# A change to a kernel

A Trainium2 kernel in raw Bass. Each change is traced through the code before it is run; then its result is given, and at the end why.

## The inputs

From the reference program:

~~~python
kernel_name = 'mk_vit_tower_d1_tok_img512_r4_4118a8'
~~~

The reference program's inputs, by name, type and shape:

~~~text
x: float32 [64, 3, 176, 208]
L0_tok_W: float32 [128, 768]
L0_tok_b: float32 [128]
L0_tok_cls_token: float32 [1, 1, 128]
L0_tok_pos_emb: float32 [1, 144, 1]
L0_attn_Wq: float32 [128, 128]
L0_attn_Wk: float32 [128, 128]
L0_attn_Wv: float32 [128, 128]
L0_attn_Wb: float32 [8, 128]
L0_attn_mixing: float32 [8, 128]
L0_attn_Wd: float32 [128, 128]
L0_attn_bd: float32 [128]
L0_ffn_gate_w: float32 [16, 128]
L0_ffn_expert_bias: float32 [16]
L0_ffn_shared_gate_up: float32 [256, 128]
L0_ffn_shared_down: float32 [128, 128]
L0_ffn_expert_gate_up: float32 [16, 256, 128]
L0_ffn_expert_down: float32 [16, 128, 128]
~~~

## The kernel

This version passes the check below. Parts that the changes do not touch are left out, as marked.

~~~python
from contextlib import ExitStack
import concourse.bass as bass
from concourse import mybir
F32 = mybir.dt.float32
F32R = mybir.dt.float32r
I32 = mybir.dt.int32
ALU = mybir.AluOpType
ACT = mybir.ActivationFunctionType
AX = mybir.AxisListType
D = 128
B = 64
NP = 143
L = NP + 1
T = B * L
PK = 6
IMG_LOAD = 2
H = 8
DH = D // H
PAIR = 2 * L
PAIRS = B // 2
HL = H * L
QT = HL // 128
SC = L // 2
TC = 512
TILES = T // TC
E = 16
NE = E + 1
TOPK = 3
EPS = 1e-5
LOWEST = -3.0e38
XN = 4
XC = 384
XT = XN * XC
XSTEPS = T // XT
def after(eng, sem, n):
    if not isinstance(n, int) or n > 0:
        eng.wait_ge(sem, n)
def norm_stage(nc, name, resid, xn, centre, mean_col, select, eye, eps, loads=()):
    N = 3
    Q = N * TC // 128
    STEPS = TILES // N
    with ExitStack() as ctx:
        def sb(what, shape, dt=F32):
            return ctx.enter_context(nc.sbuf_tensor(f"{name}_{what}", shape, dt))
        def sem(what):
            return ctx.enter_context(nc.semaphore(f"{name}_{what}"))
# ... lines 47 to 50 left out
        inv = sb("inv", [128, 128])
        inv_rows = sb("inv_rows", [128, 128])
        cen_ps = ctx.enter_context(nc.psum_tensor(f"{name}_cen_ps", [D, N, TC], F32))
        inv_ps = ctx.enter_context(nc.psum_tensor(f"{name}_inv_ps", [D, N, TC], F32))
        var_ps = ctx.enter_context(nc.psum_tensor(f"{name}_var_ps", [128, 512], F32))
        turn_ps = ctx.enter_context(nc.psum_tensor(f"{name}_turn_ps", [128, 512], F32))
        x_high, x_split, centred, squared = sem("x_high"), sem("x_split"), sem("centred"), sem("squared")
        var_ready, std_ready, inv_ready = sem("var_ready"), sem("std_ready"), sem("inv_ready")
        loaded = sem("loaded")
        turned, rows_ready, spread, normed = sem("turned"), sem("rows_ready"), sem("spread"), sem("normed")
        block = ctx.enter_context(nc.Block())
        def steps(eng, step):
            for i in range(2):
                step(i, i, False)
            with eng.Fori(1, STEPS // 2 - 1) as i:
                step(i * 2, 0, False)
                step(i * 2 + 1, 1, False)
            for i in range(STEPS - 2, STEPS):
                step(i, i % 2, i == STEPS - 1)
        @block.tensor
        def _(pe):
            def centring(i, k):
                pe.wait_ge(x_split, i * N + k + 1)
                after(pe, squared, (i - 1) * N + k + 1)
                pe.matmul(cen_ps[:, k, :], centre[:, :], x_hi[:, k, :], start=True, stop=False)
                pe.matmul(cen_ps[:, k, :], centre[:, :], x_lo[:, k, :], start=False, stop=True).then_inc(centred, 1)
            def step(i, par, last):
                after(pe, std_ready, i)
                for k in range(N):
                    pe.wait_ge(squared, i * N + k + 1)
                    for q in range(4 * k, 4 * k + 4):
                        mm = pe.matmul(var_ps[:, q:q + 1], sq[:, k, bass.ts(q % 4, 128)], mean_col[:, :],
                                       start=True, stop=True, skip_group_check=True)
                mm.then_inc(var_ready, 1)
                if not last:
                    centring(i + 1, 0)
                    centring(i + 1, 1)
                pe.wait_ge(inv_ready, i + 1)
                pe.transpose(turn_ps[:, 0:128], inv[:, :], eye[:, :]).then_inc(turned, 1)
                if not last:
                    centring(i + 1, 2)
                pe.wait_ge(rows_ready, i + 1)
                for k in range(N):
                    after(pe, normed, (i - 1) * N + k + 1)
                    for q in range(4 * k, 4 * k + 4):
                        mm = pe.matmul(inv_ps[:, k, bass.ts(q % 4, 128)], select[:, q, :], inv_rows[:, :],
                                       start=True, stop=True, skip_group_check=True)
                    mm.then_inc(spread, 1)
            for k in range(N):
                centring(0, k)
            steps(pe, step)
        @block.scalar
        def _(act):
            def step(i, par, last):
                for k in range(N):
                    act.wait_ge(centred, i * N + k + 1)
                    after(act, var_ready, i)
                    act.activation(sq[:, k, :], cen_ps[:, k, :], ACT.Square)
                    after(act, normed, (i - 2) * N + k + 1)
                    act.activation(cen[:, par, k, :], cen_ps[:, k, :], ACT.Copy).then_inc(squared, 1)
                act.wait_ge(var_ready, i + 1)
                after(act, inv_ready, i)
                act.activation(std[:, :], var_ps[:, 0:Q], ACT.Sqrt, bias=eps[:, 0:1]).then_inc(std_ready, 1)
            steps(act, step)
        @block.sync
        def _(sp):
            for dst, src in loads:
                sp.dma_start(dst, src).then_inc(loaded, 16)
            if loads:
                sp.wait_ge(loaded, 16 * len(loads))
        @block.gpsimd
        def _(pool):
            def low_parts(i):
                for k in range(N):
                    pool.wait_ge(x_high, i * N + k + 1)
                    pool.tensor_tensor(x_lo[:, k, :], resid[:, bass.ds(i * (N * TC) + k * TC, TC)],
                                       x_hi[:, k, :].bitcast(F32), ALU.subtract).then_inc(x_split, 1)
            low_parts(0)
            with pool.Fori(1, STEPS) as i:
                low_parts(i)
        @block.vector
        def _(dve):
            def high_parts(i):
                for k in range(N):
                    after(dve, centred, (i - 1) * N + k + 1)
                    dve.tensor_scalar(x_hi[:, k, :], resid[:, bass.ds(i * (N * TC) + k * TC, TC)], 1.0, None,
                                      ALU.mult).then_inc(x_high, 1)
            def step(i, par, last):
                dve.wait_ge(std_ready, i + 1)
                after(dve, turned, i)
                dve.reciprocal(inv[:, 0:Q], std[:, :]).then_inc(inv_ready, 1)
                dve.wait_ge(turned, i + 1)
                after(dve, spread, i * N)
                dve.tensor_copy(inv_rows[:, :], turn_ps[:, 0:128]).then_inc(rows_ready, 1)
                if not isinstance(i, int) or i < STEPS - 2:
                    high_parts(i + 2)
                for k in range(N):
                    dve.wait_ge(spread, i * N + k + 1)
                    dve.tensor_tensor(xn[:, bass.ds(i * (N * TC) + k * TC, TC)], cen[:, par, k, :],
                                      inv_ps[:, k, :], ALU.mult).then_inc(normed, 1)
            dve.memset(inv[:, Q:128], 0.0)
            high_parts(0)
            high_parts(1)
            steps(dve, step)
def tower(nc, xp, w_tok, cols, pos, wq, wk, wv_t, wd_t, gate_t, ebias, egu_t, ed_t, ident, centring, powers, out):
    LC = IMG_LOAD * NP
    outer = ExitStack()
    with outer:
        def sb(name, shape, dt=F32):
            return outer.enter_context(nc.sbuf_tensor(name, shape, dt))
        resid = sb("resid", [D, T])
        xn = sb("xn", [D, T])
        gu_hi = sb("gu_hi", [D, NE, 2 * D], F32R)
        gu_lo = sb("gu_lo", [D, NE, 2 * D], F32R)
        b_hi = sb("b_hi", [D, H, D], F32R)
        b_lo = sb("b_lo", [D, H, D], F32R)
        centre = sb("centre", [D, D], F32R)
        select = sb("select", [D, 12, D])
        mean_col = sb("mean_col", [D, 1])
        ones = sb("ones", [D, D])
        eps = sb("eps", [D, 1])
        eye = sb("eye", [D, D])
        wv_sb = sb("wv_sb", [D, D])
        wd_sb = sb("wd_sb", [D, D])
        gw_sb = sb("gw_sb", [D, E])
        eb_sb = sb("eb_sb", [128, E])
# ... lines 177 to 180 left out
        gates_dram = nc.dram_tensor("gates_dram", (XSTEPS, E, XT), F32, kind="Internal").ap()
        with ExitStack() as ctx:
            def sb2(name, shape, dt=F32):
                return ctx.enter_context(nc.sbuf_tensor(name, shape, dt))
            def sem(name):
                return ctx.enter_context(nc.semaphore(name))
# ... lines 187 to 193 left out
            emb_ps = ctx.enter_context(nc.psum_tensor("emb_ps", [D, 4, 512], F32))
            b_ps = ctx.enter_context(nc.psum_tensor("b_ps", [D, 2, 512], F32))
# ... lines 196 to 208 left out
            LOADS = B // IMG_LOAD
            @block.sync
            def _(sp):
                sp.dma_start(wt_sb[:, :, :], w_tok.rearrange("k p d -> p k d")).then_inc(wt_in, 16)
                sp.dma_start(col_sb[:, :], cols).then_inc(pos_in, 16)
                sp.dma_start(posb[:, :], pos.partition_broadcast(D)).then_inc(pos_in, 16)
                def load(i):
                    for s in range(4):
                        after(sp, mm_done, (i - 1) * 4 + s + 1)
                        sp.dma_start(patches[:, s, :, :],
                                     xp[bass.ds(i * 4 + s, 1)].rearrange("o p k n -> (o p) k n")).then_inc(load_in[s], 16)
                load(0)
                with sp.Fori(1, LOADS // 4) as i:
                    load(i)
            @block.scalar
            def _(act):
                act.dma_start(wq_sb[:, :], wq).then_inc(attn_in, 16)
                act.dma_start(wk_sb[:, :], wk).then_inc(attn_in, 16)
                act.dma_start(wv_sb[:, :], wv_t).then_inc(rest_in, 16)
                act.dma_start(wd_sb[:, :], wd_t).then_inc(rest_in, 16)
                act.dma_start(gw_sb[:, :], gate_t).then_inc(rest_in, 16)
                act.dma_start(eye[:, :], ident).then_inc(rest_in, 16)
                act.dma_start(centre_raw[:, :], centring).then_inc(rest_in, 16)
                act.dma_start(eb_sb[:, :], ebias.partition_broadcast(128)).then_inc(rest_in, 16)
                act.dma_start(pow_sb[:, :], powers).then_inc(rest_in, 16)
                for h in range(0, H, 4):
                    act.wait_ge(b_ready, h // 4 + 1)
                    act.activation(b_hi[:, h:h + 4, :], b_ps[:, h // 4, :].rearrange("p (a b) -> p a b", a=4),
                                   ACT.Copy).then_inc(b_high, 1)
                act.wait_ge(rest_in, 16 * 7)
                act.activation(centre[:, :], centre_raw[:, :], ACT.Copy)
                for q in range(12):
                    act.activation(select[:, q, :], eye[:, q:q + 1].broadcast_to([D, D]), ACT.Copy)
            @block.gpsimd
            def _(pool):
                pool.memset(mean_col[:, :], 1.0 / D)
                pool.memset(ones[:, :], 1.0)
                pool.memset(eps[:, :], EPS)
            @block.tensor
            def _(pe):
                for h in range(H):
                    pe.wait_ge(wkm_ready, h + 1)
                    mm = pe.matmul(b_ps[:, h // 4, bass.ts(h % 4, D)], wq_sb[:, :], wkm[:, h, :],
                                   start=True, stop=True, skip_group_check=True)
                    if h % 4 == 3:
                        mm.then_inc(b_ready, 1)
                pe.wait_ge(wt_in, 16)
                def step(i):
                    for s in range(4):
                        pe.wait_ge(load_in[s], i * 16 + 16)
                        after(pe, stored, (i - 1) * 4 + s + 1)
                        for k in range(PK):
                            mm = pe.matmul(emb_ps[:, s, 0:LC], wt_sb[:, k, :], patches[:, s, k, :],
                                           start=(k == 0), stop=(k == PK - 1))
                        mm.then_inc(mm_done, 1)
                step(0)
                with pe.Fori(1, LOADS // 4) as i:
                    step(i)
# ... lines 267 to 290 left out
        with ExitStack() as ctx:
            def sb3(name, shape, dt=F32):
                return ctx.enter_context(nc.sbuf_tensor(name, shape, dt))
            def sem(name):
                return ctx.enter_context(nc.semaphore(name))
# ... lines 296 to 306 left out
            ps = ctx.enter_context(nc.psum_tensor("attn_ps", [128, 8, 512], F32))
# ... lines 308 to 328 left out
            ORDER = [("s", 0, 0), ("s", 0, 1), ("s", 0, 2), ("y", 0), ("s", 1, 0), ("y", 1), ("y", 2), ("s", 1, 1),
# ... lines 330 to 332 left out
            Y_BY_VECTOR = [0, 1, 2, 3, 4, 6]
            ADD_AT = (0, 1)
            INVERT_AFTER = [("t", 0, 1), ("t", 0, 3)]
            T_BY_VECTOR = [(0, 0), (0, 1), (0, 3), (0, 5), (1, 1), (1, 3), (1, 5)]
# ... lines 337 to 356 left out
            def _(pool):
                def one_round(j, par):
                    if has(j, 0, PAIRS - 2):
                        low_part(j + 1)
                    if has(j, 0, PAIRS - 1):
                        for m in range(2):
                            pool.wait_ge(inv_ready, j * 2 + m + 1)
                            pool.tensor_tensor(probs[:, par, m, :, :], probs[:, par, m, :, :],
                                               inv_sum[:, par, m, :].unsqueeze(2).broadcast_to([128, QT, L]),
                                               ALU.mult).then_inc(probs_ready, 1)
                def low_part(j):
                    pool.wait_ge(x_high, j + 1)
                    pool.tensor_tensor(x_lo[:, :], x_st[:, :], x_hi[:, :].bitcast(F32),
                                       ALU.subtract).then_inc(split_done, 1)
                low_part(0)
                rounds(pool, one_round)
# ... lines 373 to 488 left out
            def _(dve):
                def copy_x(j):
                    src = xn[:, bass.ds(j * PAIR, PAIR)]
                    dve.tensor_scalar(x_st[:, :], src, 1.0, None, ALU.mult)
                    dve.tensor_scalar(x_hi[:, :], src, 1.0, None, ALU.mult).then_inc(x_high, 1)
                def store_v(j, par):
                    values = ps[0:SC, 6, :].rearrange("s (q j o c) -> s q j o c", q=4, j=4, o=2)
# ... lines 496 to 498 left out
                def add_output(j):
                    dve.wait_ge(o_ready, j + 1)
                    cols_ = resid[:, bass.ds(j * PAIR, PAIR)]
                    dve.scalar_tensor_tensor(cols_, ps[:, 7, 0:PAIR], col_sb[:, 2:3], cols_,
                                             ALU.add, ALU.add).then_inc(added, 1)
                def invert(j, par, m):
                    dve.wait_ge(exp_done, j * 2 + m + 1)
                    dve.reciprocal(inv_sum[:, par, m, :], row_sum[:, par, m, :]).then_inc(inv_ready, 1)
                def one_round(j, par):
                    if has(j, 0, PAIRS - 1):
# ... lines 509 to 514 left out
                    for what, *arg in ORDER:
                        if what == "s" and has(j, 0, PAIRS - 1):
# ... lines 517 to 520 left out
                            dve.tensor_reduce(neg_max[:, par, m, 3 * g:3 * g + 3],
                                              ps[:, 3 * m + g, 0:3 * L].rearrange("p (a l) -> p a l", a=3),
                                              AX.X, ALU.max, negate=True).then_inc(max_ready, 1)
                        store(dve, j, par, True, what, *arg)
                        if (what, *arg) in INVERT_AFTER and has(j, 0, PAIRS - 1):
# ... lines 526 to 534 left out
        down_hi = sb("down_hi", [D, NE, D], F32R)
        down_lo = sb("down_lo", [D, NE, D], F32R)
        raw = ExitStack()
        gu_raw = raw.enter_context(nc.sbuf_tensor("gu_raw", [D, NE, 2 * D], F32))
        down_raw = raw.enter_context(nc.sbuf_tensor("down_raw", [D, NE, D], F32))
        norm_stage(nc, "norm2", resid, xn, centre, mean_col, select, eye, eps,
                   [(gu_raw[:, :, :], egu_t), (down_raw[:, :, :], ed_t)])
        with ExitStack() as ctx:
            def sb4(name, shape, dt=F32):
                return ctx.enter_context(nc.sbuf_tensor(name, shape, dt))
            def sem(name):
                return ctx.enter_context(nc.semaphore(name))
            N = 3
            Q = N * TC // 128
            W = E + 8
            note = sb4("note", [D, 1])
            x_copy = sb4("x_copy", [D, N, TC])
# ... lines 552 to 557 left out
            counts = sb4("counts", [1, XSTEPS * Q * E])
            taken = sb4("taken", [1, XSTEPS, E])
# ... lines 560 to 567 left out
            tok_ps = ctx.enter_context(nc.psum_tensor("tok_ps", [128, 512], F32))
            gate_ps = ctx.enter_context(nc.psum_tensor("gate_ps", [E, N, TC], F32))
            count_ps = ctx.enter_context(nc.psum_tensor("count_ps", [128, 512], F32))
            count_ready = sem("count_ready")
            weights_high = sem("weights_high")
            x_copied = sem("x_copied")
            x_used = sem("x_used")
            aff_ready = sem("aff_ready")
            dve_step = sem("dve_step")
            gate_ready = sem("gate_ready")
            gate_turned = sem("gate_turned")
            gate_stored = sem("gate_stored")
            gate_out = sem("gate_out")
            counted = sem("counted")
            flagged = sem("flagged")
            block = ctx.enter_context(nc.Block())
            STEPS = TILES // N
            @block.tensor
            def _(pe):
                def logits(i):
                    after(pe, aff_ready, i)
                    for k in range(N):
                        pe.wait_ge(x_copied, i * N + k + 1)
                        for j in range(4):
                            mm = pe.matmul(tok_ps[:, bass.ts(4 * k + j, E)], x_copy[:, k, bass.ts(j, 128)], gw_sb[:, :],
                                           start=True, stop=True, skip_group_check=True)
                        mm.then_inc(x_used, 1)
                def turn_gates(i):
                    pe.wait_ge(gate_ready, i + 1)
                    pe.matmul(count_ps[0:1, 0:Q * E], ones[:, 0:1], chosen[:, :, :].rearrange("p q e -> p (q e)"),
                              start=True, stop=True).then_inc(count_ready, 1)
                    for k in range(N):
                        after(pe, gate_stored, (i - 1) * N + k + 1)
                        for j in range(4):
                            mm = pe.transpose(gate_ps[:, k, bass.ts(j, 128)], gate[:, 4 * k + j, :], eye[:, :])
                        mm.then_inc(gate_turned, 1)
                logits(0)
                logits(1)
                turn_gates(0)
                with pe.Fori(1, STEPS - 1) as i:
                    logits(i + 1)
                    turn_gates(i)
                turn_gates(STEPS - 1)
            @block.scalar
            def _(act):
                def affinities(i):
                    act.wait_ge(x_used, i * N + N)
                    after(act, gate_ready, i)
                    act.activation(aff[:, :, :], tok_ps[:, 0:Q * E].rearrange("p (q e) -> p q e", e=E),
                                   ACT.Sigmoid).then_inc(aff_ready, 1)
                def store_gates(i):
                    after(act, gate_out, i * 16)
                    for k in range(N):
                        act.wait_ge(gate_turned, i * N + k + 1)
                        act.activation(gate_t_sb[:, k, :], gate_ps[:, k, :], ACT.Identity).then_inc(gate_stored, 1)
                def copy_x(i):
                    after(act, x_used, i * N)
                    act.activation(note[:, :], eps[:, :], ACT.Copy)
                    for k in range(N):
                        act.activation(x_copy[:, k, :], xn[:, bass.ds(i * (N * TC) + k * TC, TC)],
                                       ACT.Copy).then_inc(x_copied, 1)
                copy_x(0)
                affinities(0)
                copy_x(1)
                affinities(1)
                copy_x(2)
                store_gates(0)
                with act.Fori(1, STEPS - 2) as i:
                    affinities(i + 1)
                    copy_x(i + 2)
                    store_gates(i)
                affinities(STEPS - 1)
                store_gates(STEPS - 2)
                store_gates(STEPS - 1)
            @block.gpsimd
            def _(pool):
                for e in range(NE):
                    pool.wait_ge(weights_high, e + 1)
                    pool.tensor_tensor(gu_lo[:, e, :], gu_raw[:, e, :], gu_hi[:, e, :].bitcast(F32), ALU.subtract)
                    pool.tensor_tensor(down_lo[:, e, :], down_raw[:, e, :], down_hi[:, e, :].bitcast(F32),
                                       ALU.subtract)
            @block.vector
            def _(dve):
                dve.memset(score[:, :, :], LOWEST)
                dve.memset(wanted[:, :, :], LOWEST).then_inc(dve_step, 1)
                for e in range(NE):
                    dve.tensor_scalar(gu_hi[:, e, :], gu_raw[:, e, :], 1.0, None, ALU.mult)
                    dve.tensor_scalar(down_hi[:, e, :], down_raw[:, e, :], 1.0, None,
                                      ALU.mult).then_inc(weights_high, 1)
                dve.wait_ge(dve_step, 1)
                CH = 8
                def keep_counts(i):
                    dve.wait_ge(count_ready, i + 1)
                    dve.tensor_scalar(counts[:, bass.ds(i * (Q * E), Q * E)],
                                      count_ps[0:1, 0:Q * E], 1.0, None, ALU.mult).then_inc(counted, 1)
                def step(i):
                    base = i * CH + 1
                    dve.wait_ge(aff_ready, i + 1)
                    dve.tensor_tensor(score[:, :, 0:E], aff[:, :, :],
                                      eb_sb[:, :].unsqueeze(1).broadcast_to([128, Q, E]), ALU.add).then_inc(dve_step, 1)
                    dve.wait_ge(dve_step, base + 1)
                    dve.memset(total_eps[:, :], 0.0)
                    for q in range(Q):
                        a = dve.max(top[:, q, :], score[:, q, 0:E])
                    a.then_inc(dve_step, 1)
                    dve.wait_ge(dve_step, base + 2)
                    dve.tensor_copy(wanted[:, :, 0:TOPK], top[:, :, 0:TOPK]).then_inc(dve_step, 1)
                    dve.wait_ge(dve_step, base + 3)
                    dve.memset(inv[:, :], 0.0)
                    for q in range(Q):
                        a = dve.match_replace(left[:, q, :], wanted[:, q, :], score[:, q, :], LOWEST)
                    a.then_inc(dve_step, 1)
                    if not isinstance(i, int) or i > 0:
                        keep_counts(i - 1)
                    dve.wait_ge(dve_step, base + 4)
                    dve.tensor_scalar(chosen[:, :, :], left[:, :, 0:E], LOWEST, None, ALU.is_le)
                    dve.scalar_tensor_tensor(picked[:, :, :], left[:, :, 0:E], LOWEST, aff[:, :, :],
                                             ALU.is_le, ALU.mult).then_inc(dve_step, 1)
                    dve.wait_ge(dve_step, base + 5)
                    dve.tensor_reduce(total[:, :], picked[:, :, :], AX.X, ALU.add).then_inc(dve_step, 1)
                    dve.wait_ge(dve_step, base + 6)
                    dve.tensor_scalar(total_eps[:, :], total[:, :], 1e-9, None, ALU.add).then_inc(dve_step, 1)
                    dve.wait_ge(dve_step, base + 7)
                    dve.reciprocal(inv[:, :], total_eps[:, :]).then_inc(dve_step, 1)
                    dve.wait_ge(dve_step, base + 8)
                    after(dve, gate_turned, i * N)
                    dve.tensor_tensor(gate[:, :, :], picked[:, :, :],
                                      inv[:, :].unsqueeze(2).broadcast_to([128, Q, E]), ALU.mult).then_inc(gate_ready, 1)
                step(0)
                with dve.Fori(1, STEPS) as i:
                    step(i)
                keep_counts(STEPS - 1)
                dve.wait_ge(counted, STEPS)
                dve.tensor_reduce(taken[:, :, :], counts[:, :].rearrange("o (s q e) -> o s e q", q=Q, e=E),
                                  AX.X, ALU.add).then_inc(flagged, 1)
                dve.wait_ge(flagged, 1)
                dve.scalar_tensor_tensor(bits[:, :, :], taken[:, :, :], 0.5,
                                         pow_sb[:, :].unsqueeze(1).broadcast_to([1, XSTEPS, E]),
                                         ALU.is_gt, ALU.mult).then_inc(flagged, 1)
                dve.wait_ge(flagged, 2)
                dve.tensor_reduce(bit_sum[:, :], bits[:, :, :], AX.X, ALU.add).then_inc(flagged, 1)
                dve.wait_ge(flagged, 3)
                dve.tensor_copy(active[:, :], bit_sum[:, :])
            @block.sync
            def _(sp):
                with sp.Fori(0, STEPS) as i:
                    sp.wait_ge(gate_stored, i * N + N)
                    sp.dma_start(gates_dram[bass.ds(i, 1)].rearrange("o e (k c) -> (o e) k c", k=N),
                                 gate_t_sb[:, :, :]).then_inc(gate_out, 16)
                sp.wait_ge(gate_out, STEPS * 16)
        raw.close()
        with ExitStack() as ctx:
            def sb5(name, shape, dt=F32):
                return ctx.enter_context(nc.sbuf_tensor(name, shape, dt))
            def sem(name):
                return ctx.enter_context(nc.semaphore(name))
# ... lines 724 to 734 left out
            g_ps = ctx.enter_context(nc.psum_tensor("g_ps", [D, 2, 512], F32))
            u_ps = ctx.enter_context(nc.psum_tensor("u_ps", [D, 2, 512], F32))
            acc_ps = ctx.enter_context(nc.psum_tensor("acc_ps", [D, XN, 512], F32))
# ... lines 738 to 753 left out
            block = ctx.enter_context(nc.Block())
            def over_steps(eng, eng_name, shared_unit, routed_unit, counters, closing=lambda i: None):
                used = eng.alloc_register(f"{eng_name}_used")
                def load_used(i):
# ... lines 758 to 790 left out
            def _(sp):
                routed = sp.alloc_register("sp_routed")
                buf = sp.alloc_register("sp_buf")
                sp.reg_mov(routed, 0)
                sp.reg_mov(buf, 0)
                def load_gates(i, e):
                    r, b = sp.snap(routed), sp.snap(buf)
                    sp.wait_ge(gates_free, r + 1)
                    for half in range(2):
                        part = bass.ts(half, XT // 2)
                        sp.wait_ge(gates_in[half], r * 16 + 16)
                        sp.dma_start(gates[:, bass.ds(b + half * (XT // 2), XT // 2)],
                                     gates_dram[bass.ds(i, 1), e - 1, part].partition_broadcast(D)
                                     ).then_inc(gates_in[half], 16)
                    sp.reg_sub(buf, XT, buf)
                over_steps(sp, "sp", lambda i: None, load_gates, [(routed, 0, 1)])
# ... lines 807 to 970 left out
def kernel(**inputs):
# ... lines 972 to 1000 left out
    for name, v in laid.items():
        arrays[name] = np.ascontiguousarray(v)
        args.append(nc.dram_tensor(name, arrays[name].shape, F32, kind="ExternalInput").ap())
    out = nc.dram_tensor("out", (D, T), F32, kind="ExternalOutput").ap()
# ... lines 1005 to 1008 left out
~~~

## The check

Each version is built for the chip and then run in the instruction-level simulator with its race detector on. The run must end, and the outputs must be finite and agree with the reference within bounds. A version can fail by a data race, a semaphore race, a deadlock, NaN or inf, wrong values, a read of memory that it has not written, or a refusal by the build. The simulator fills memory that was never written with NaN and refuses most reads of bytes that still belong to an earlier tile.

## Change 1, to the kernel above

~~~diff
--- before.py
+++ after.py
@@ -1,4 +1,5 @@
 from contextlib import ExitStack
+from types import SimpleNamespace
 import concourse.bass as bass
 from concourse import mybir
 F32 = mybir.dt.float32
@@ -35,7 +36,7 @@
 def after(eng, sem, n):
     if not isinstance(n, int) or n > 0:
         eng.wait_ge(sem, n)
-def norm_stage(nc, name, resid, xn, centre, mean_col, select, eye, eps, loads=()):
+def norm_stage(nc, name, resid, xn, centre, mean_col, select, eye, eps, beside=None):
     N = 3
     Q = N * TC // 128
     STEPS = TILES // N
@@ -53,11 +54,11 @@
         cen_ps = ctx.enter_context(nc.psum_tensor(f"{name}_cen_ps", [D, N, TC], F32))
         inv_ps = ctx.enter_context(nc.psum_tensor(f"{name}_inv_ps", [D, N, TC], F32))
         var_ps = ctx.enter_context(nc.psum_tensor(f"{name}_var_ps", [128, 512], F32))
-        turn_ps = ctx.enter_context(nc.psum_tensor(f"{name}_turn_ps", [128, 512], F32))
         x_high, x_split, centred, squared = sem("x_high"), sem("x_split"), sem("centred"), sem("squared")
         var_ready, std_ready, inv_ready = sem("var_ready"), sem("std_ready"), sem("inv_ready")
-        loaded = sem("loaded")
         turned, rows_ready, spread, normed = sem("turned"), sem("rows_ready"), sem("spread"), sem("normed")
+        if beside:
+            beside = beside(ctx, var_ps, normed)
         block = ctx.enter_context(nc.Block())
         def steps(eng, step):
             for i in range(2):
@@ -86,7 +87,9 @@
                     centring(i + 1, 0)
                     centring(i + 1, 1)
                 pe.wait_ge(inv_ready, i + 1)
-                pe.transpose(turn_ps[:, 0:128], inv[:, :], eye[:, :]).then_inc(turned, 1)
+                pe.transpose(var_ps[:, 128:256], inv[:, :], eye[:, :]).then_inc(turned, 1)
+                if beside:
+                    beside.pe(pe, i)
                 if not last:
                     centring(i + 1, 2)
                 pe.wait_ge(rows_ready, i + 1)
@@ -96,9 +99,16 @@
                         mm = pe.matmul(inv_ps[:, k, bass.ts(q % 4, 128)], select[:, q, :], inv_rows[:, :],
                                        start=True, stop=True, skip_group_check=True)
                     mm.then_inc(spread, 1)
+                    if beside:
+                        beside.pe_late(pe, i, k)
             for k in range(N):
                 centring(0, k)
             steps(pe, step)
+            if beside:
+                for i in (STEPS, STEPS + 1):
+                    beside.pe(pe, i)
+                    for k in range(N):
+                        beside.pe_late(pe, i, k)
         @block.scalar
         def _(act):
             def step(i, par, last):
@@ -111,13 +121,18 @@
                 act.wait_ge(var_ready, i + 1)
                 after(act, inv_ready, i)
                 act.activation(std[:, :], var_ps[:, 0:Q], ACT.Sqrt, bias=eps[:, 0:1]).then_inc(std_ready, 1)
+                if beside:
+                    beside.act(act, i)
+            if beside:
+                beside.act_start(act)
             steps(act, step)
-        @block.sync
-        def _(sp):
-            for dst, src in loads:
-                sp.dma_start(dst, src).then_inc(loaded, 16)
-            if loads:
-                sp.wait_ge(loaded, 16 * len(loads))
+            if beside:
+                for i in (STEPS, STEPS + 1):
+                    beside.act(act, i)
+        if beside:
+            @block.sync
+            def _(sp):
+                beside.sync(sp)
         @block.gpsimd
         def _(pool):
             def low_parts(i):
@@ -126,8 +141,12 @@
                     pool.tensor_tensor(x_lo[:, k, :], resid[:, bass.ds(i * (N * TC) + k * TC, TC)],
                                        x_hi[:, k, :].bitcast(F32), ALU.subtract).then_inc(x_split, 1)
             low_parts(0)
+            if beside:
+                beside.pool(pool, 0)
             with pool.Fori(1, STEPS) as i:
                 low_parts(i)
+                if beside:
+                    beside.pool(pool, i)
         @block.vector
         def _(dve):
             def high_parts(i):
@@ -136,22 +155,36 @@
                     dve.tensor_scalar(x_hi[:, k, :], resid[:, bass.ds(i * (N * TC) + k * TC, TC)], 1.0, None,
                                       ALU.mult).then_inc(x_high, 1)
             def step(i, par, last):
+                if beside:
+                    beside.dve_first(dve, i)
                 dve.wait_ge(std_ready, i + 1)
                 after(dve, turned, i)
                 dve.reciprocal(inv[:, 0:Q], std[:, :]).then_inc(inv_ready, 1)
                 dve.wait_ge(turned, i + 1)
                 after(dve, spread, i * N)
-                dve.tensor_copy(inv_rows[:, :], turn_ps[:, 0:128]).then_inc(rows_ready, 1)
+                dve.tensor_copy(inv_rows[:, :], var_ps[:, 128:256]).then_inc(rows_ready, 1)
                 if not isinstance(i, int) or i < STEPS - 2:
                     high_parts(i + 2)
+                if beside:
+                    beside.dve_second(dve, i)
                 for k in range(N):
                     dve.wait_ge(spread, i * N + k + 1)
                     dve.tensor_tensor(xn[:, bass.ds(i * (N * TC) + k * TC, TC)], cen[:, par, k, :],
                                       inv_ps[:, k, :], ALU.mult).then_inc(normed, 1)
+                if beside:
+                    beside.dve_last(dve, i)
             dve.memset(inv[:, Q:128], 0.0)
             high_parts(0)
             high_parts(1)
+            if beside:
+                beside.dve_start(dve)
             steps(dve, step)
+            if beside:
+                for i in (STEPS, STEPS + 1):
+                    beside.dve_first(dve, i)
+                    beside.dve_second(dve, i)
+                    beside.dve_last(dve, i)
+                beside.dve_end(dve)
 def tower(nc, xp, w_tok, cols, pos, wq, wk, wv_t, wd_t, gate_t, ebias, egu_t, ed_t, ident, centring, powers, out):
     LC = IMG_LOAD * NP
     outer = ExitStack()
@@ -537,9 +570,7 @@
         raw = ExitStack()
         gu_raw = raw.enter_context(nc.sbuf_tensor("gu_raw", [D, NE, 2 * D], F32))
         down_raw = raw.enter_context(nc.sbuf_tensor("down_raw", [D, NE, D], F32))
-        norm_stage(nc, "norm2", resid, xn, centre, mean_col, select, eye, eps,
-                   [(gu_raw[:, :, :], egu_t), (down_raw[:, :, :], ed_t)])
-        with ExitStack() as ctx:
+        def route(ctx, misc_ps, normed):
             def sb4(name, shape, dt=F32):
                 return ctx.enter_context(nc.sbuf_tensor(name, shape, dt))
             def sem(name):
@@ -547,16 +578,17 @@
             N = 3
             Q = N * TC // 128
             W = E + 8
+            STEPS = TILES // N
+            CH = 8
+            x_copy = sb4("x_copy", [D, N, TC])
             note = sb4("note", [D, 1])
-            x_copy = sb4("x_copy", [D, N, TC])
             aff = sb4("aff", [128, Q, E])
             score = sb4("score", [128, Q, W])
             top = sb4("top", [128, Q, 8])
             wanted = sb4("wanted", [128, Q, 8])
             left = sb4("left", [128, Q, W])
             chosen = sb4("chosen", [128, Q, E])
-            counts = sb4("counts", [1, XSTEPS * Q * E])
-            taken = sb4("taken", [1, XSTEPS, E])
+            counts = sb4("counts", [1, XSTEPS * E])
             bits = sb4("bits", [1, XSTEPS, E])
             bit_sum = sb4("bit_sum", [1, XSTEPS])
             picked = sb4("picked", [128, Q, E])
@@ -565,156 +597,147 @@
             inv = sb4("inv", [128, Q])
             gate = sb4("gate", [128, Q, E])
             gate_t_sb = sb4("gate_t_sb", [E, N, TC])
-            tok_ps = ctx.enter_context(nc.psum_tensor("tok_ps", [128, 512], F32))
-            gate_ps = ctx.enter_context(nc.psum_tensor("gate_ps", [E, N, TC], F32))
-            count_ps = ctx.enter_context(nc.psum_tensor("count_ps", [128, 512], F32))
-            count_ready = sem("count_ready")
-            weights_high = sem("weights_high")
+            gate_ps = ctx.enter_context(nc.psum_tensor("gate_ps", [E, TC], F32))
+            tok_ps = misc_ps[:, 256:256 + Q * E]
+            count_ps = misc_ps[0:1, 256 + Q * E:256 + Q * E + E]
+            raw_in = sem("raw_in")
+            weight_high = sem("weight_high")
             x_copied = sem("x_copied")
             x_used = sem("x_used")
             aff_ready = sem("aff_ready")
             dve_step = sem("dve_step")
             gate_ready = sem("gate_ready")
+            count_ready = sem("count_ready")
+            counted = sem("counted")
+            flagged = sem("flagged")
             gate_turned = sem("gate_turned")
             gate_stored = sem("gate_stored")
             gate_out = sem("gate_out")
-            counted = sem("counted")
-            flagged = sem("flagged")
-            block = ctx.enter_context(nc.Block())
-            STEPS = TILES // N
-            @block.tensor
-            def _(pe):
-                def logits(i):
-                    after(pe, aff_ready, i)
-                    for k in range(N):
-                        pe.wait_ge(x_copied, i * N + k + 1)
-                        for j in range(4):
-                            mm = pe.matmul(tok_ps[:, bass.ts(4 * k + j, E)], x_copy[:, k, bass.ts(j, 128)], gw_sb[:, :],
-                                           start=True, stop=True, skip_group_check=True)
-                        mm.then_inc(x_used, 1)
-                def turn_gates(i):
-                    pe.wait_ge(gate_ready, i + 1)
-                    pe.matmul(count_ps[0:1, 0:Q * E], ones[:, 0:1], chosen[:, :, :].rearrange("p q e -> p (q e)"),
-                              start=True, stop=True).then_inc(count_ready, 1)
-                    for k in range(N):
-                        after(pe, gate_stored, (i - 1) * N + k + 1)
-                        for j in range(4):
-                            mm = pe.transpose(gate_ps[:, k, bass.ts(j, 128)], gate[:, 4 * k + j, :], eye[:, :])
-                        mm.then_inc(gate_turned, 1)
-                logits(0)
-                logits(1)
-                turn_gates(0)
-                with pe.Fori(1, STEPS - 1) as i:
-                    logits(i + 1)
-                    turn_gates(i)
-                turn_gates(STEPS - 1)
-            @block.scalar
-            def _(act):
-                def affinities(i):
-                    act.wait_ge(x_used, i * N + N)
-                    after(act, gate_ready, i)
-                    act.activation(aff[:, :, :], tok_ps[:, 0:Q * E].rearrange("p (q e) -> p q e", e=E),
-                                   ACT.Sigmoid).then_inc(aff_ready, 1)
-                def store_gates(i):
-                    after(act, gate_out, i * 16)
-                    for k in range(N):
-                        act.wait_ge(gate_turned, i * N + k + 1)
-                        act.activation(gate_t_sb[:, k, :], gate_ps[:, k, :], ACT.Identity).then_inc(gate_stored, 1)
-                def copy_x(i):
-                    after(act, x_used, i * N)
+            def within(i, lo):
+                return not isinstance(i, int) or 0 <= i - lo < STEPS
+            def pe_logits(pe, i):
+                if not within(i, 1):
+                    return
+                after(pe, aff_ready, i - 1)
+                for k in range(N):
+                    pe.wait_ge(x_copied, (i - 1) * N + k + 1)
+                    for j in range(4):
+                        mm = pe.matmul(tok_ps[:, bass.ts(4 * k + j, E)], x_copy[:, k, bass.ts(j, 128)], gw_sb[:, :],
+                                       start=True, stop=True, skip_group_check=True)
+                    mm.then_inc(x_used, 1)
+            def pe_turn_gates(pe, i, k):
+                if not within(i, 2):
+                    return
+                if k == 0:
+                    pe.wait_ge(gate_ready, i - 1)
+                    for q in range(Q):
+                        mm = pe.matmul(count_ps, ones[:, 0:1], chosen[:, q, :], start=(q == 0), stop=(q == Q - 1),
+                                       skip_group_check=True)
+                    mm.then_inc(count_ready, 1)
+                pe.wait_ge(gate_stored, (i - 2) * N + k + 1)
+                for j in range(4):
+                    mm = pe.transpose(gate_ps[:, bass.ts(j, 128)], gate[:, 4 * k + j, :], eye[:, :])
+                mm.then_inc(gate_turned, 1)
+            def act_start(act):
+                act.activation(note[:, :], eps[:, :], ACT.Copy).then_inc(gate_stored, 1)
+            def act_step(act, i):
+                if within(i, 1):
+                    act.wait_ge(normed, i * N)
+                    after(act, x_used, (i - 1) * N)
                     act.activation(note[:, :], eps[:, :], ACT.Copy)
                     for k in range(N):
-                        act.activation(x_copy[:, k, :], xn[:, bass.ds(i * (N * TC) + k * TC, TC)],
+                        act.activation(x_copy[:, k, :], xn[:, bass.ds((i - 1) * (N * TC) + k * TC, TC)],
                                        ACT.Copy).then_inc(x_copied, 1)
-                copy_x(0)
-                affinities(0)
-                copy_x(1)
-                affinities(1)
-                copy_x(2)
-                store_gates(0)
-                with act.Fori(1, STEPS - 2) as i:
-                    affinities(i + 1)
-                    copy_x(i + 2)
-                    store_gates(i)
-                affinities(STEPS - 1)
-                store_gates(STEPS - 2)
-                store_gates(STEPS - 1)
-            @block.gpsimd
-            def _(pool):
-                for e in range(NE):
-                    pool.wait_ge(weights_high, e + 1)
-                    pool.tensor_tensor(gu_lo[:, e, :], gu_raw[:, e, :], gu_hi[:, e, :].bitcast(F32), ALU.subtract)
-                    pool.tensor_tensor(down_lo[:, e, :], down_raw[:, e, :], down_hi[:, e, :].bitcast(F32),
-                                       ALU.subtract)
-            @block.vector
-            def _(dve):
+                    act.wait_ge(x_used, i * N)
+                    after(act, gate_ready, i - 1)
+                    act.activation(aff[:, :, :], tok_ps.rearrange("p (q e) -> p q e", e=E),
+                                   ACT.Sigmoid).then_inc(aff_ready, 1)
+                if within(i, 2):
+                    act.wait_ge(gate_out, (i - 1) * 16)
+                    for k in range(N):
+                        act.wait_ge(gate_turned, (i - 2) * N + k + 1)
+                        act.activation(gate_t_sb[:, k, :], gate_ps[:, :], ACT.Identity).then_inc(gate_stored, 1)
+            def pool_step(pool, i):
+                if isinstance(i, int):
+                    pool.memset(note[:, :], 0.0)
+                    pool.memset(total_eps[:, :], 0.0).then_inc(gate_out, 16)
+                    pool.wait_ge(raw_in, 32)
+                for m in range(2 if isinstance(i, int) else 3):
+                    e = m if isinstance(i, int) else i * 3 - 1 + m
+                    for width, src, hi, lo in ((2 * D, gu_raw, gu_hi, gu_lo), (D, down_raw, down_hi, down_lo)):
+                        cols_ = bass.ds(e * width, width)
+                        src, hi, lo = (t[:, :, :].rearrange("d e c -> d (e c)")[:, cols_] for t in (src, hi, lo))
+                        pool.tensor_tensor(hi, src, ones[:, 0:1].broadcast_to([D, width]),
+                                           ALU.mult).then_inc(weight_high, 1)
+                        pool.wait_ge(weight_high, e * 2 + (1 if width == 2 * D else 2))
+                        pool.tensor_tensor(lo, src, hi.bitcast(F32), ALU.subtract)
+            def dve_start(dve):
                 dve.memset(score[:, :, :], LOWEST)
                 dve.memset(wanted[:, :, :], LOWEST).then_inc(dve_step, 1)
-                for e in range(NE):
-                    dve.tensor_scalar(gu_hi[:, e, :], gu_raw[:, e, :], 1.0, None, ALU.mult)
-                    dve.tensor_scalar(down_hi[:, e, :], down_raw[:, e, :], 1.0, None,
-                                      ALU.mult).then_inc(weights_high, 1)
                 dve.wait_ge(dve_step, 1)
-                CH = 8
-                def keep_counts(i):
-                    dve.wait_ge(count_ready, i + 1)
-                    dve.tensor_scalar(counts[:, bass.ds(i * (Q * E), Q * E)],
-                                      count_ps[0:1, 0:Q * E], 1.0, None, ALU.mult).then_inc(counted, 1)
-                def step(i):
-                    base = i * CH + 1
-                    dve.wait_ge(aff_ready, i + 1)
-                    dve.tensor_tensor(score[:, :, 0:E], aff[:, :, :],
-                                      eb_sb[:, :].unsqueeze(1).broadcast_to([128, Q, E]), ALU.add).then_inc(dve_step, 1)
-                    dve.wait_ge(dve_step, base + 1)
-                    dve.memset(total_eps[:, :], 0.0)
-                    for q in range(Q):
-                        a = dve.max(top[:, q, :], score[:, q, 0:E])
-                    a.then_inc(dve_step, 1)
-                    dve.wait_ge(dve_step, base + 2)
-                    dve.tensor_copy(wanted[:, :, 0:TOPK], top[:, :, 0:TOPK]).then_inc(dve_step, 1)
-                    dve.wait_ge(dve_step, base + 3)
-                    dve.memset(inv[:, :], 0.0)
-                    for q in range(Q):
-                        a = dve.match_replace(left[:, q, :], wanted[:, q, :], score[:, q, :], LOWEST)
-                    a.then_inc(dve_step, 1)
-                    if not isinstance(i, int) or i > 0:
-                        keep_counts(i - 1)
-                    dve.wait_ge(dve_step, base + 4)
-                    dve.tensor_scalar(chosen[:, :, :], left[:, :, 0:E], LOWEST, None, ALU.is_le)
-                    dve.scalar_tensor_tensor(picked[:, :, :], left[:, :, 0:E], LOWEST, aff[:, :, :],
-                                             ALU.is_le, ALU.mult).then_inc(dve_step, 1)
-                    dve.wait_ge(dve_step, base + 5)
-                    dve.tensor_reduce(total[:, :], picked[:, :, :], AX.X, ALU.add).then_inc(dve_step, 1)
-                    dve.wait_ge(dve_step, base + 6)
-                    dve.tensor_scalar(total_eps[:, :], total[:, :], 1e-9, None, ALU.add).then_inc(dve_step, 1)
-                    dve.wait_ge(dve_step, base + 7)
-                    dve.reciprocal(inv[:, :], total_eps[:, :]).then_inc(dve_step, 1)
-                    dve.wait_ge(dve_step, base + 8)
-                    after(dve, gate_turned, i * N)
-                    dve.tensor_tensor(gate[:, :, :], picked[:, :, :],
-                                      inv[:, :].unsqueeze(2).broadcast_to([128, Q, E]), ALU.mult).then_inc(gate_ready, 1)
-                step(0)
-                with dve.Fori(1, STEPS) as i:
-                    step(i)
-                keep_counts(STEPS - 1)
+            def dve_top(dve, i):
+                if not within(i, 2):
+                    return
+                base = (i - 2) * CH + 1
+                dve.wait_ge(aff_ready, i - 1)
+                dve.tensor_tensor(score[:, :, 0:E], aff[:, :, :],
+                                  eb_sb[:, :].unsqueeze(1).broadcast_to([128, Q, E]), ALU.add).then_inc(dve_step, 1)
+                dve.wait_ge(dve_step, base + 1)
+                dve.memset(total_eps[:, :], 0.0)
+                for q in range(Q):
+                    a = dve.max(top[:, q, :], score[:, q, 0:E])
+                a.then_inc(dve_step, 1)
+                dve.wait_ge(dve_step, base + 2)
+                dve.tensor_copy(wanted[:, :, 0:TOPK], top[:, :, 0:TOPK]).then_inc(dve_step, 1)
+            def dve_gates(dve, i):
+                if not within(i, 2):
+                    return
+                base = (i - 2) * CH + 1
+                dve.wait_ge(dve_step, base + 3)
+                dve.memset(inv[:, :], 0.0)
+                for q in range(Q):
+                    a = dve.match_replace(left[:, q, :], wanted[:, q, :], score[:, q, :], LOWEST)
+                a.then_inc(dve_step, 1)
+                dve.wait_ge(dve_step, base + 4)
+                dve.tensor_scalar(chosen[:, :, :], left[:, :, 0:E], LOWEST, None, ALU.is_le)
+                dve.scalar_tensor_tensor(picked[:, :, :], left[:, :, 0:E], LOWEST, aff[:, :, :],
+                                         ALU.is_le, ALU.mult).then_inc(dve_step, 1)
+                dve.wait_ge(dve_step, base + 5)
+                dve.tensor_reduce(total[:, :], picked[:, :, :], AX.X, ALU.add).then_inc(dve_step, 1)
+                dve.wait_ge(dve_step, base + 6)
+                dve.tensor_scalar(total_eps[:, :], total[:, :], 1e-9, None, ALU.add).then_inc(dve_step, 1)
+                dve.wait_ge(dve_step, base + 7)
+                dve.reciprocal(inv[:, :], total_eps[:, :]).then_inc(dve_step, 1)
+                dve.wait_ge(dve_step, base + 8)
+                dve.wait_ge(gate_stored, (i - 2) * N + 1)
+                dve.tensor_tensor(gate[:, :, :], picked[:, :, :],
+                                  inv[:, :].unsqueeze(2).broadcast_to([128, Q, E]), ALU.mult).then_inc(gate_ready, 1)
+            def dve_counts(dve, i):
+                if within(i, 2):
+                    dve.wait_ge(count_ready, i - 1)
+                    dve.tensor_scalar(counts[:, bass.ds((i - 2) * E, E)], count_ps, 1.0, None,
+                                      ALU.mult).then_inc(counted, 1)
+            def dve_flags(dve):
                 dve.wait_ge(counted, STEPS)
-                dve.tensor_reduce(taken[:, :, :], counts[:, :].rearrange("o (s q e) -> o s e q", q=Q, e=E),
-                                  AX.X, ALU.add).then_inc(flagged, 1)
-                dve.wait_ge(flagged, 1)
-                dve.scalar_tensor_tensor(bits[:, :, :], taken[:, :, :], 0.5,
+                dve.scalar_tensor_tensor(bits[:, :, :], counts[:, :].rearrange("o (s e) -> o s e", e=E), 0.5,
                                          pow_sb[:, :].unsqueeze(1).broadcast_to([1, XSTEPS, E]),
                                          ALU.is_gt, ALU.mult).then_inc(flagged, 1)
+                dve.wait_ge(flagged, 1)
+                dve.tensor_reduce(bit_sum[:, :], bits[:, :, :], AX.X, ALU.add).then_inc(flagged, 1)
                 dve.wait_ge(flagged, 2)
-                dve.tensor_reduce(bit_sum[:, :], bits[:, :, :], AX.X, ALU.add).then_inc(flagged, 1)
-                dve.wait_ge(flagged, 3)
                 dve.tensor_copy(active[:, :], bit_sum[:, :])
-            @block.sync
-            def _(sp):
+            def sync(sp):
+                sp.dma_start(gu_raw[:, :, :], egu_t).then_inc(raw_in, 16)
+                sp.dma_start(down_raw[:, :, :], ed_t).then_inc(raw_in, 16)
                 with sp.Fori(0, STEPS) as i:
-                    sp.wait_ge(gate_stored, i * N + N)
+                    sp.wait_ge(gate_stored, i * N + N + 1)
                     sp.dma_start(gates_dram[bass.ds(i, 1)].rearrange("o e (k c) -> (o e) k c", k=N),
                                  gate_t_sb[:, :, :]).then_inc(gate_out, 16)
-                sp.wait_ge(gate_out, STEPS * 16)
+                sp.wait_ge(gate_out, STEPS * 16 + 16)
+            return SimpleNamespace(pe=pe_logits, pe_late=pe_turn_gates, act_start=act_start, act=act_step,
+                                   pool=pool_step, dve_start=dve_start, dve_first=dve_top, dve_second=dve_gates,
+                                   dve_last=dve_counts, dve_end=dve_flags, sync=sync)
+        norm_stage(nc, "norm2", resid, xn, centre, mean_col, select, eye, eps, route)
         raw.close()
         with ExitStack() as ctx:
             def sb5(name, shape, dt=F32):
~~~

### Trace

1. The diff, in order.
 - The import adds `SimpleNamespace`. `norm_stage` swaps `loads` for `beside`.
 - PSUM: `turn_ps` goes. The transpose result moves to `var_ps[:, 128:256]`. Semaphore `loaded` goes.
 - Hooks are added on PE (after the transpose and after each spread), ACT, Pool, DVE and SP, with extra trips at STEPS and STEPS+1.
 - The routing block becomes `route`. `tok_ps` is `misc_ps[:, 256:448]` and `count_ps` is `misc_ps[0:1, 448:464]`, both inside `var_ps`. `gate_ps` shrinks to one bank.
 - `counts` shrinks to 96 values and `taken` goes. New semaphores are `raw_in` and `weight_high`.
 - `gate_stored` gets one starting increment from ACT, and `gate_out` gets 16 from Pool.
 - The hi/lo weight split moves to Pool. The DMA loads move into `sync`.

2. Constants: T = 64·144 = 9216, TILES = 18, N = 3, STEPS = 6, Q = 12, XT = 1536, XSTEPS = 6. The hooks cover i = 0..7. `within(i, 1)` passes 1..6 and `within(i, 2)` passes 2..7. In the Fori part (trips 2..3 of the loop body) the values of i, 2 to 3, are in range for both. On PE, ACT and DVE, trips 0, 1, 4, 5, 6 and 7 are written outside the Fori. Each tile is routed exactly once.

3. PSUM space: `cen_ps` 3 banks, `inv_ps` 3, `var_ps` 1, `gate_ps` 1, for a total of 8. That fits.

4. SBUF space, in bytes per partition.
 - Outer buffers: resid and xn 73728, gu pair 34816, b pair 8192, the small constants about 8840.
 - Down pair 17408, raw 26112.
 - The norm buffers are partly left out. By use they are x_hi, x_lo, sq and two halves of cen, 30720, plus about 1072.
 - Route: 19372, of which x_copy and gate_t_sb are 12288.
 - The sum is about 220260. The Trainium skill's SBUF page gives 224 KiB active (229376) and about 208 KiB (212992) after the descriptor scratch.
 - How much scratch this kernel reserves is set in lines left out (`kernel`), and no printed DMA is issued from Pool. This remains a build risk and cannot be settled from the printed lines.

5. Weights on Pool. Trip 0 takes e = 0, 1. Trips 1..5 take e = 3i−1+m, which is 2..4 up to 14..16. That makes 17 experts. For e = 2 the first wait is `weight_high` ≥ 5: four increments came from e = 0, 1 and one from this hi write. For e = 16 the waits are 33 and 34. The raw tensors are covered by `pool.wait_ge(raw_in, 32)`, which needs the full count of both DMAs. `ones` was written in an earlier block. All operands are in SBUF, so Pool may touch them.

6. Does the pipeline deadlock?
 - At i = 1, ACT waits `normed` ≥ 3 (DVE step 0) and copies x. PE reaches `pe_logits` after `inv_ready` ≥ 2, which of ACT's step 1 needs only `std_ready` 2, issued before `act_step`. `x_used` reaches 3 and `aff_ready` reaches 1.
 - At i = 2, DVE takes `aff_ready` ≥ 1 and `gate_stored` ≥ 1 (from `act_start`), and raises `gate_ready` to 1. PE after spread k = 0 takes `gate_ready` ≥ 1, counts, and turns k = 0 with `gate_stored` ≥ 1. ACT has `gate_out` ≥ 16 from Pool and stores, giving 2. PE k = 1 waits for 2.
 - At i = 7, `gate_ready` ≥ 6 and `gate_stored` up to 18 are met; the final store gives 19. SP's last trip waits for 5·3+4 = 19. The final `gate_out` is 6·16+16 = 112.
 - No cycle appears.

7. Can the shared `gate_out` be met by different increments? The first DMA needs `gate_stored` ≥ 4, and ACT reaches that only after its own wait for `gate_out` ≥ 16. Only Pool's increment can satisfy that wait. This closes.

8. Accumulation in the shared bank. The twelve count matmuls are consecutive on PE, with start only at q = 0. No other `start=True` falls among them, so their bits survive. All other writes there are single matmuls or a transpose. The values hold.

9. Who writes `note`? `act_start` does `act.activation(note[:, :], eps[:, :], ACT.Copy).then_inc(gate_stored, 1)` before ACT's step 0, with no wait in front. Pool does `pool.memset(note[:, :], 0.0)` after `low_parts(0)`. Is one ordered before the other? Pool has waited only for `x_high` 1..3. DVE's `high_parts(0)` raises those with `after(dve, centred, -2..0)`, which emits no wait. Nothing on that path comes from ACT. In the other direction ACT has waited for nothing. Both write the same D×1 bytes in one block, so this is an unordered write against write.

10. Do later writers of `note` share that? ACT's write at i = 1 follows `centred` ≥ 4, which needs `x_split` ≥ 4, raised by Pool after the memset in its stream. That one is covered through `low_parts(1)`. Pool's `total_eps` memset against DVE's at i = 2 is covered by the same chain, since DVE finished step 1. Only the `act_start` pair is bare.

11. The merged bank. At i = 1, PE runs `pe.transpose(var_ps[:, 128:256], ...).then_inc(turned, 1)` and then `pe_logits`, whose waits are `aff_ready` (0, skipped) and `x_copied` ≥ 1. DVE, after `turned` ≥ 2, runs `dve.tensor_copy(inv_rows[:, :], var_ps[:, 128:256])`. Does anything hold the logits matmuls until that copy ends? `x_copied` comes from ACT, which needs `normed` ≥ 3, and that is step 0. `rows_ready` is waited on only after `beside.pe`. So PE may write columns 256..447 while DVE reads 128..255 in the same bank and all quadrants. The Trainium skill's PSUM page says such a pair collides although the columns differ. The former routing block, opened only after the norm stage had ended, had prevented this.

12. A further pair in that bank: DVE's count copy waits for `count_ready` ≥ i−1, while PE's next var matmuls wait only for `std_ready` and `squared`. The copy comes after DVE's `normed` work, so PE can already be in the next trip. This is the same kind of conflict on quadrant 0.

13. Weighing. The semaphore counts and accumulation are sound. Two places leave accesses unordered: `note` between ACT and Pool at the start of the stage, and `var_ps` between DVE reads and PE writes from i = 1. The `note` pair is met first and has no ordering on any schedule. The SBUF total is a rival at build time, if the full scratch is reserved. The forecast is a data race.

Verdict before the run: it fails with a data race (chance of passing: 9 in 100).

### Result

The version was refused by the build.

~~~text
AssertionError: ran out of SBUF while allocating tensor picked (dt.float32[128, 12, 16]); need 768B, have 72B (base=229272, top=229344)
  line 740, in tower: norm_stage(nc, "norm2", resid, xn, centre, mean_col, select, eye, eps, route)
  line 61, in norm_stage: beside = beside(ctx, var_ps, normed)
  line 594, in route: picked = sb4("picked", [128, Q, E])
  line 575, in sb4: return ctx.enter_context(nc.sbuf_tensor(name, shape, dt))
~~~

## Trying a fix

Step 4 named this build risk: `picked` needs 768 B, and 72 B remain between 229272 and 229344. The route tensors from `picked` on still need 7824 B. Closing `b_hi` and `b_lo` before norm2 returns 8192 B. The waits mend steps 9, 11 and 12.

~~~diff
--- before.py
+++ after.py
@@ -90,4 +90,5 @@
                 pe.transpose(var_ps[:, 128:256], inv[:, :], eye[:, :]).then_inc(turned, 1)
                 if beside:
+                    pe.wait_ge(rows_ready, i + 1)
                     beside.pe(pe, i)
                 if not last:
@@ -196,6 +197,4 @@
         gu_hi = sb("gu_hi", [D, NE, 2 * D], F32R)
         gu_lo = sb("gu_lo", [D, NE, 2 * D], F32R)
-        b_hi = sb("b_hi", [D, H, D], F32R)
-        b_lo = sb("b_lo", [D, H, D], F32R)
         centre = sb("centre", [D, D], F32R)
         select = sb("select", [D, 12, D])
@@ -213,4 +212,7 @@
         active = sb("active", [1, XSTEPS], I32)
         gates_dram = nc.dram_tensor("gates_dram", (XSTEPS, E, XT), F32, kind="Internal").ap()
+        score_weights = ExitStack()
+        b_hi = score_weights.enter_context(nc.sbuf_tensor("b_hi", [D, H, D], F32R))
+        b_lo = score_weights.enter_context(nc.sbuf_tensor("b_lo", [D, H, D], F32R))
         with ExitStack() as ctx:
             def sb2(name, shape, dt=F32):
@@ -566,4 +568,5 @@
                 rounds(dve, one_round)
                 add_output(PAIRS - 1)
+        score_weights.close()
         down_hi = sb("down_hi", [D, NE, D], F32R)
         down_lo = sb("down_lo", [D, NE, D], F32R)
@@ -630,4 +633,5 @@
                     return
                 if k == 0:
+                    pe.wait_ge(aff_ready, i if within(i, 1) else STEPS)
                     pe.wait_ge(gate_ready, i - 1)
                     for q in range(Q):
@@ -639,4 +643,6 @@
                     mm = pe.transpose(gate_ps[:, bass.ts(j, 128)], gate[:, 4 * k + j, :], eye[:, :])
                 mm.then_inc(gate_turned, 1)
+                if k == N - 1:
+                    pe.wait_ge(counted, i - 1)
             def act_start(act):
                 act.activation(note[:, :], eps[:, :], ACT.Copy).then_inc(gate_stored, 1)
@@ -660,5 +666,4 @@
             def pool_step(pool, i):
                 if isinstance(i, int):
-                    pool.memset(note[:, :], 0.0)
                     pool.memset(total_eps[:, :], 0.0).then_inc(gate_out, 16)
                     pool.wait_ge(raw_in, 32)
~~~

The route should end near 228904, about 440 B below 229344. The later `b_hi` and `b_lo` keep last-in, first-out order if the left-out lines allocate nothing persistent after them. ACT alone writes `note`. The waits on `rows_ready`, `aff_ready` and `counted` keep PE from writing the `var_ps` bank during reads, and each awaited producer can advance without PE's next work. Hidden uses of `b_hi`, or another race, remain the main risks. Chance of passing: 66 in 100.

The patched version passed the check.

The pass confirms that the patched version fits and that freeing `b_hi` and `b_lo` after attention serves this program; it was not run on a chip. The space part cures the refusal and keeps the fused stage. "The waits mend steps 9, 11 and 12" is wrong for step 9, where the deleted `memset` of `note` does it. No run tested that deletion or the three waits alone. The wait on `aff_ready` mends none of the three steps: it orders the count matmuls after ACT's Sigmoid read of `tok_ps`, a pair in the same bank that the trace does not name.

## Why change 1 failed

The deciding rule is that all SBUF tensors live at one time must fit below the allocator's top, which comes from the message. Before the change the routing block opened only after the `ExitStack` of `norm_stage` had released `sq`, `cen`, `x_hi`, `x_lo` and the rest. Now `beside = beside(ctx, var_ps, normed)` allocates inside that stack. `gate_t_sb` has 16 rows, yet its 6144 B count on every partition.

On a chip. The build refuses this version, so no program exists and nothing reaches a chip.

The trace in hindsight. Step 4 went wrong. It summed 220260 B, quoted 212992 B as usable, and yet ended with "cannot be settled from the printed lines". The sum was already 7268 B over the limit it cited. That no printed DMA is issued from Pool was no ground to count the scratch as free. The message fits a reservation: the route takes 11548 B before `picked`, ignoring padding, so it began near 217724. That is 16836 B above the trace's 200888, or 16384 plus 452, the latter likely small tensors that are left out.

Step 13 called the `note` pair "met first", but allocation precedes any run. The unordered writes of `note` (step 9) and the shared `var_ps` bank (steps 11 and 12) stand in the code, but no run of the failing version tested them, and the patched version changes both along with the space. Step 13 is also wrong that only two places are unordered: at trip i, PE's count matmuls wait for `gate_ready` ≥ i−1, which does not depend on ACT's Sigmoid of that trip, so they may write the `var_ps` bank while ACT reads `tok_ps`.

To carry over. When a change nests one stage's buffers inside another's lifetime, add up every tensor live at the peak and compare it with the limit less the 16 KiB DMA scratch. A sum already over that limit calls for a build refusal as the forecast, ahead of any race.
